# A change to a kernel

A Trainium2 kernel in Tile for eight cores. Each change is traced through the code before it is run; then its result is given, and at the end why.

## The inputs

From the reference program:

~~~python
kernel_name = 'mk_seq_preln_d1_jaxref_r4_826e3a'
_drawn_inputs = setup_float32
def setup_float32(seed: int=0):
    np.random.seed(seed)
    _w = jnp.asarray
    def _L0_attn_setup():
        import jax, jax.numpy as jnp
        import numpy as np
        import math
        B, N, E, D = (4, 2048, 256, 64)
        key = jax.random.key(0)
        kx, kq, kk, kv, ko = jax.random.split(key, 5)
        x = jax.random.normal(kx, (B, N, E), dtype=jnp.float32)
        wq = jnp.sign(jax.random.normal(kq, (D, E), dtype=jnp.float32)) / math.sqrt(E)
        wk = jnp.sign(jax.random.normal(kk, (D, E), dtype=jnp.float32)) / math.sqrt(E)
        wv = jnp.sign(jax.random.normal(kv, (D, E), dtype=jnp.float32)) / math.sqrt(E)
        wo = jnp.sign(jax.random.normal(ko, (E, D), dtype=jnp.float32)) / math.sqrt(D)
        return {'x': x, 'wq': wq, 'wk': wk, 'wv': wv, 'wo': wo}
    _L0_attn_in = _L0_attn_setup()
    def _L0_ffn_setup():
        import jax, jax.numpy as jnp
        import numpy as np
        import math
        BETA = 0.9
        THRESHOLD = 1.0
        NUM_STEPS = 5
        ALPHA = 2.0
        @jax.custom_vjp
        def spike_fn(u):
            return (u > 0).astype(u.dtype)
        def _spike_fwd(u):
            return (spike_fn(u), u)
        def _spike_bwd(u, g):
            s = jnp.pi / 2.0 * ALPHA * u
            return (g * (ALPHA / 2.0) / (1.0 + s * s),)
        spike_fn.defvjp(_spike_fwd, _spike_bwd)
        key = jax.random.key(0)
        k1, k2, k3 = jax.random.split(key, 3)
        n_embd = 256
        x = jax.random.normal(k1, (4, 512, n_embd), dtype=jnp.float32)
        W_fc = jax.random.normal(k2, (4 * n_embd, n_embd), dtype=jnp.float32) / math.sqrt(n_embd)
        W_proj = jax.random.normal(k3, (n_embd, 4 * n_embd), dtype=jnp.float32) / math.sqrt(4 * n_embd)
        return {'x': x, 'W_fc': W_fc, 'W_proj': W_proj}
    _L0_ffn_in = _L0_ffn_setup()
    _d = {'L0_attn_x': _L0_attn_in['x'], 'L0_attn_wq': _L0_attn_in['wq'], 'L0_attn_wk': _L0_attn_in['wk'], 'L0_attn_wv': _L0_attn_in['wv'], 'L0_attn_wo': _L0_attn_in['wo'], 'L0_ffn_W_fc': _L0_ffn_in['W_fc'], 'L0_ffn_W_proj': _L0_ffn_in['W_proj']}
    _x0 = _d['L0_attn_x']
    _d['L0_attn_x'] = jax.random.normal(jax.random.fold_in(jax.random.key(0), 1), (8, 1024, 256), dtype=_x0.dtype)
    del _x0
    return _d
def setup_float32(seed=0):
    import zlib
    import numpy as np
    out = dict(_drawn_inputs(seed))
    spreads = {}
    factors = {}
    for name, (base, spread) in spreads.items():
        noise = np.random.default_rng([zlib.crc32(name.encode()), seed]).standard_normal(out[name].shape)
        drawn = base * np.exp(spread * noise) if base else spread * noise
        out[name] = jnp.asarray(drawn.astype(out[name].dtype))
    for name, factor in factors.items():
        out[name] = (out[name] * factor).astype(out[name].dtype)
    return out
def setup_inputs():
    return {k: jnp.asarray(v).astype(jnp.bfloat16) for k, v in setup_float32(0).items()}
~~~

## The kernel

This version passes the check below.

~~~python
import math
from contextlib import ExitStack
import concourse.tile as tile
from concourse import mybir
from concourse.bass_types import dram_disjoint_views
from concourse.libnrt import logical_to_physical_core_id
from concourse.masks import make_identity
from concourse.replica_groups import PhysicalAddress, get_dma_mask_from_physical
BF = mybir.dt.bfloat16
F32 = mybir.dt.float32
ALU = mybir.AluOpType
ACT = mybir.ActivationFunctionType
AX = mybir.AxisListType
ENG = mybir.EngineType
N_TOK = 1024
E = 256
D = 64
F = 1024
NT = 8
NCH = 4
EPS = 1e-5
ROUNDS = [(j * E, E) for j in range(NT - 1)] + [(7 * E, 128), (7 * E + 128, 128)]
def spike_thresholds():
    s = sum(0.9**i for i in range(5))
    need = [1.0, 1.0 + 0.9, 1.0 + 0.81 + 1.0, 1.0 + 0.81 + 0.9 + 1.0, 1.0 + 0.729 + 0.81 + 0.9 + 1.0]
    return [v / s for v in need]
def input_shard_spec():
    return {"L0_attn_x": (("core_a", "core_b", "hbm"), None, None)}
def flat(ap):
    return ap.rearrange("p a b -> p (a b)")
def kernel(tc: tile.TileContext, ins: dict, outs: list) -> None:
    nc = tc.nc
    x, out = ins["L0_attn_x"], outs[0]
    xv = x[0].rearrange("(p j) e -> p j e", j=NT)
    views = dram_disjoint_views(out[:, :, :], len(ROUNDS))
    thr = spike_thresholds()
    with (
        tc.sbuf_pool(name="w", bufs=1) as wp,
        tc.sbuf_pool(name="work", bufs=2) as wk,
        tc.psum_pool(name="pu", bufs=2) as pu,
        tc.psum_pool(name="px", bufs=2) as px,
        tc.psum_pool(name="py", bufs=2) as py,
    ):
        recv = [wp.tile([128, 8, n], BF, name=f"recv{r}") for r, (_, n) in enumerate(ROUNDS)]
        x_sb = wp.tile([128, NT, E], BF, name="x")
        wkv_n = wp.tile([128, E], BF, name="wkv_n")
        wq_n = wp.tile([64, E], BF, name="wq_n")
        wo_n = wp.tile([128, 2, D], BF, name="wo_n")
        wfc_n = wp.tile([128, 8, E], BF, name="wfc_n")
        wpj_n = wp.tile([128, 2, F], BF, name="wpj_n")
        ident = wp.tile([128, 128], BF, name="ident")
        warm = wp.tile([128, 512], BF, name="warm")
        wkvT = wp.tile([128, 2, 129], BF, name="wkvT")
        wqT = wp.tile([128, 2, D], BF, name="wqT")
        woT = wp.tile([64, E], BF, name="woT")
        wom = wp.tile([64, 1], BF, name="wom")
        wkv_c = wp.tile([128, E], BF, name="wkv_c")
        wq_c = wp.tile([64, E], BF, name="wq_c")
        junk = wp.tile([128, E], BF, name="junk")
        sm = wp.tile([128, 4], F32, name="sm")
        one = wp.tile([128, 1], F32, name="one")
        xT = wp.tile([128, 2, N_TOK], BF, name="xT")
        ss1 = wp.tile([128, NT], F32, name="ss1")
        junk2 = wp.tile([128, E], BF, name="junk2")
        msq = wp.tile([128, NT], F32, name="msq")
        dev = wp.tile([128, NT], F32, name="dev")
        r2 = wp.tile([128, NT], F32, name="r2")
        r1 = wp.tile([128, NT], F32, name="r1")
        k_sb = wp.tile([128, NT, D], BF, name="k_sb")
        v_sb = wp.tile([128, NT, D], BF, name="v_sb")
        q_sb = wp.tile([128, NT, D + 1], BF, name="q_sb")
        qT = wp.tile([65, N_TOK], BF, name="qT")
        eT = wp.tile([64, D], BF, name="eT")
        u_raw = wp.tile([65, E], BF, name="u_raw")
        u_cen = wp.tile([65, E], BF, name="u_cen")
        u_mean = wp.tile([65, 1], BF, name="u_mean")
        negm2 = wp.tile([128, NT], F32, name="negm2")
        wfcT = wp.tile([128, 8, 2, 128], BF, name="wfcT")
        wpjT = wp.tile([128, 8, E], BF, name="wpjT")
        x1T = [wp.tile([128, 2, 256], BF, name=f"x1T{c}") for c in range(NCH)]
        x1f = [wp.tile([128, 2, E], BF, name=f"x1f{c}") for c in range(NCH)]
        ss2 = wp.tile([128, NT], F32, name="ss2")
        rr = wp.tile([128, NT], F32, name="rr")
        def bank(pool):
            return pool.tile([128, 1024 if pool is pu else 512], F32, name="bank_" + pool.name)
        with tc.manual_schedule(engines={ENG.PE, ENG.Activation, ENG.DVE, ENG.Pool}), ExitStack() as stack:
            nc.sync.dma_start(out=x_sb[:, 0:4, :], in_=xv[:, 0:4, :])
            nc.sync.dma_start(out=wkv_n[0:64, :], in_=ins["L0_attn_wk"][:, :])
            nc.sync.dma_start(out=wkv_n[64:128, :], in_=ins["L0_attn_wv"][:, :])
            nc.sync.dma_start(out=x_sb[:, 4:8, :], in_=xv[:, 4:8, :])
            nc.sync.dma_start(out=wq_n[:], in_=ins["L0_attn_wq"][:, :])
            nc.sync.dma_start(out=wo_n[:], in_=ins["L0_attn_wo"].rearrange("(c p) d -> p c d", p=128))
            nc.sync.dma_start(out=wfc_n[:], in_=ins["L0_ffn_W_fc"].rearrange("(j p) e -> p j e", p=128))
            nc.sync.dma_start(out=wpj_n[:], in_=ins["L0_ffn_W_proj"].rearrange("(c p) f -> p c f", p=128))
            make_identity(nc, ident[:])
            nc.vector.memset(warm[:], 0.0)
            nc.vector.memset(one[:], 1.0)
            nc.scalar.activation(sm[:, 3:4], one[:], ACT.Sqrt)
            nc.vector.memset(wkvT[:, :, 128:129], -1.0 / E)
            nc.vector.memset(u_raw[64:65, :], 0.0)
            nc.vector.memset(u_cen[64:65, :], 1.0)
            nc.vector.memset(u_mean[64:65, :], 1.0)
            collective = tc.collective(
                replica_groups=[list(range(8))], shared_outs=[t[:] for t in recv], sems=len(ROUNDS) + 1
            )
            cc = stack.enter_context(collective)
            def fill(ap, n):
                for _ in range(n):
                    nc.tensor.matmul(ap, warm[:, 0:128], warm[:], start=True, stop=True)
            xps = {}
            kv = {}
            def x_transpose(c):
                xps[c] = bank(px)
                if c == 0:
                    fill(xps[c][:], 5)
                ps = xps[c][:].bitcast(BF)
                for i in range(2):
                    for k in range(2):
                        o = (k * 2 + i) * 128
                        nc.tensor.transpose(ps[:, o : o + 128], x_sb[:, 2 * c + i, k * 128 : (k + 1) * 128], ident[:])
            def x_evac(c):
                s = slice(c * 256, (c + 1) * 256)
                src = xps[c][:].bitcast(BF)[:, 0:512].rearrange("p (k t) -> p k t", k=2)
                nc.vector.tensor_copy(xT[:, :, s], src)
            def x_square(j):
                if j in (6, 7):
                    nc.vector.tensor_tensor_reduce(
                        junk2[:], x_sb[:, j, :], x_sb[:, j, :], 1.0, 0.0, ALU.mult, ALU.add, ss1[:, j : j + 1]
                    )
                else:
                    nc.scalar.activation(junk[:], x_sb[:, j, :], ACT.Square, accum_out=ss1[:, j : j + 1])
            def project(c):
                h, o = c // 2, (c % 2) * 2
                if o == 0:
                    kv[h] = bank(pu)
                for i in range(2):
                    j = 2 * c + i
                    b = (o + i) * 256
                    for k in range(2):
                        nc.tensor.matmul(
                            kv[h][:, b : b + 129], xT[:, k, j * 128 : (j + 1) * 128], wkvT[:, k, :], start=(k == 0), stop=(k == 1)
                        )
            def half_view(h):
                return kv[h][:].rearrange("p (i n) -> p i n", i=4), slice(4 * h, 4 * h + 4)
            def half_stats(h):
                v, s = half_view(h)
                nc.scalar.activation(msq[:, s], v[:, :, 128], ACT.Square, scale=16.0)
                nc.vector.scalar_tensor_tensor(
                    dev[:, s], ss1[:, s], E * EPS, msq[:, s], op0=ALU.add, op1=ALU.subtract
                )
                nc.vector.reciprocal(r2[:, s], dev[:, s])
            def half_k(h):
                v, s = half_view(h)
                nc.scalar.copy(k_sb[:, s, :], v[:, :, 0:D])
                nc.scalar.copy(q_sb[:, s, D], v[:, :, 128])
            def half_v(h):
                v, s = half_view(h)
                nc.vector.tensor_tensor(
                    v_sb[:, s, :], v[:, :, D : 2 * D], r2[:, s].unsqueeze(2).to_broadcast([128, 4, D]), op=ALU.mult
                )
            def half_r(h):
                s = slice(4 * h, 4 * h + 4)
                nc.scalar.activation(r1[:, s], r2[:, s], ACT.Sqrt)
            wps = bank(py)
            wpb = wps[:].bitcast(BF)
            x_transpose(0)
            x_transpose(1)
            for j in range(4):
                x_square(j)
            nc.scalar.activation(junk[0:64, :], wq_n[:], ACT.Copy, accum_out=sm[0:64, 1:2])
            x_square(4)
            x_square(5)
            nc.gpsimd.tensor_scalar(wq_c[:], wq_n[:], float(E), sm[0:64, 1:2], op0=ALU.mult, op1=ALU.subtract)
            nc.vector.reduce_sum(sm[:, 0:1], wkv_n[:], axis=AX.X)
            x_evac(0)
            nc.vector.tensor_scalar(wkv_c[:], wkv_n[:], float(E), sm[:, 0:1], op0=ALU.mult, op1=ALU.subtract)
            x_evac(1)
            for k in range(2):
                nc.tensor.transpose(wpb[:, k * 128 : (k + 1) * 128], wkv_c[:, k * 128 : (k + 1) * 128], ident[:])
            x_square(6)
            nc.vector.tensor_copy(wkvT[:, :, 0:128], wpb[:, 0:256].rearrange("p (k n) -> p k n", k=2))
            x_square(7)
            x_transpose(2)
            project(0)
            x_transpose(3)
            x_evac(2)
            x_evac(3)
            project(1)
            half_stats(0)
            half_k(0)
            project(2)
            project(3)
            half_v(0)
            for k in range(2):
                nc.tensor.transpose(wpb[0:64, 512 + k * 128 : 512 + (k + 1) * 128], wo_n[:, k, :], ident[:])
            for k in range(2):
                nc.tensor.transpose(wpb[:, 256 + k * 64 : 256 + (k + 1) * 64], wq_c[:, k * 128 : (k + 1) * 128], ident[0:64, 0:64])
            half_stats(1)
            nc.vector.tensor_copy(flat(wqT[:]), wpb[:, 256:384])
            half_k(1)
            half_v(1)
            half_r(0)
            nc.scalar.activation(woT[:], wpb[0:64, 512:768], ACT.Copy, accum_out=sm[0:64, 2:3])
            nc.gpsimd.tensor_scalar(wom[:], sm[0:64, 2:3], -1.0 / E, None, op0=ALU.mult)
            wfps = bank(pu)[:].bitcast(BF)
            def wfc_transpose(f):
                for k in range(2):
                    o = (f * 2 + k) * 128
                    nc.tensor.transpose(wfps[:, o : o + 128], wfc_n[:, f, k * 128 : (k + 1) * 128], ident[:])
            def wfc_evac(f, n, copy):
                copy(wfcT[:, f : f + n].rearrange("p a b c -> p (a b c)"), wfps[:, f * 256 : (f + n) * 256])
            for f in range(4):
                wfc_transpose(f)
            wfc_evac(0, 2, nc.scalar.copy)
            half_r(1)
            qps = bank(px)
            for j in range(NT):
                for k in range(2):
                    nc.tensor.matmul(
                        qps[:, j * D : (j + 1) * D], xT[:, k, j * 128 : (j + 1) * 128], wqT[:, k, :], start=(k == 0), stop=(k == 1)
                    )
            eu = bank(px)
            for j in range(NT):
                nc.tensor.matmul(eu[0:64, 0:64], v_sb[:, j, :], k_sb[:, j, :], start=(j == 0), stop=(j == NT - 1))
            def q_scale(h):
                s = slice(4 * h, 4 * h + 4)
                nc.vector.tensor_tensor(
                    q_sb[:, s, 0:D],
                    qps[:, h * 256 : (h + 1) * 256].rearrange("p (i d) -> p i d", i=4),
                    r1[:, s].unsqueeze(2).to_broadcast([128, 4, D]),
                    op=ALU.mult,
                )
            qtp = [bank(py), None]
            def q_transpose(j):
                if j == 4:
                    qtp[1] = bank(py)
                ps = qtp[j // 4][:].bitcast(BF)
                o = (j % 4) * 128
                nc.tensor.transpose(ps[0:65, o : o + 128], q_sb[:, j, :], ident[:])
            def q_evac(j, n):
                ps = qtp[j // 4][:].bitcast(BF)
                o = (j % 4) * 128
                nc.scalar.copy(qT[:, j * 128 : (j + n) * 128], ps[0:65, o : o + n * 128])
            def wpj_transpose(g):
                ps = bank(py)[:].bitcast(BF)
                for i in range(4):
                    for k in range(2):
                        f = 4 * g + i
                        o = (i * 2 + k) * 128
                        nc.tensor.transpose(ps[:, o : o + 128], wpj_n[:, k, f * 128 : (f + 1) * 128], ident[:])
                return ps
            q_scale(0)
            for f in (4, 5):
                wfc_transpose(f)
            nc.scalar.activation(eT[:], eu[0:64, 0:64], ACT.Copy, scale=math.sqrt(3.0 / D) * 2.0**-12)
            q_scale(1)
            q_transpose(0)
            q_transpose(1)
            nc.tensor.matmul(eu[0:64, 64 : 64 + E], eT[:], woT[:], start=True, stop=True)
            nc.tensor.matmul(eu[0:64, 320:321], eT[:], wom[:], start=True, stop=True)
            q_evac(0, 2)
            nc.vector.tensor_scalar(u_cen[0:64, :], eu[0:64, 64 : 64 + E], eu[0:64, 320:321], None, op0=ALU.add)
            for f in (6, 7):
                wfc_transpose(f)
            for j in range(4, NT):
                q_transpose(j)
            wfc_evac(2, 2, nc.scalar.copy)
            nc.scalar.copy(u_raw[0:64, :], eu[0:64, 64 : 64 + E])
            nc.scalar.copy(u_mean[0:64, :], eu[0:64, 320:321])
            xa = {}
            us = {}
            hs = {}
            ys = {}
            yb = {}
            mk = {}
            def attn(c):
                a, b = bank(px), bank(px)
                for k in range(2):
                    nc.tensor.matmul(
                        a[:, k * 256 : (k + 1) * 256],
                        u_cen[:, k * 128 : (k + 1) * 128],
                        qT[:, c * 256 : (c + 1) * 256],
                        start=True,
                        stop=True,
                    )
                xa[c] = a, b
                for i in range(2):
                    j = 2 * c + i
                    nc.tensor.matmul(
                        b[:, i * 256 : (i + 1) * 256], qT[:, j * 128 : (j + 1) * 128], u_raw[:], start=True, stop=True
                    )
            def x1_transposed(c):
                a = xa[c][0]
                step = 1 if c == 0 else 2
                for k in range(0, 2, step):
                    nc.vector.tensor_tensor(
                        x1T[c][:, k : k + step, :],
                        a[:, k * 256 : (k + step) * 256].rearrange("p (k t) -> p k t", k=step),
                        xT[:, k : k + step, c * 256 : (c + 1) * 256],
                        op=ALU.add,
                    )
            ats = {}
            def attn_evac(c):
                ats[c] = wk.tile([128, 512], F32, name="at")
                nc.scalar.copy(ats[c][:], xa[c][1][:])
            def resid(j):
                c, i = j // 2, j % 2
                nc.gpsimd.tensor_tensor(x1f[c][:, i, :], ats[c][:, i * E : (i + 1) * E], x_sb[:, j, :], op=ALU.add)
            def stats2(j):
                c, i = j // 2, j % 2
                nc.scalar.activation(
                    junk[:], x1f[c][:, i, :], ACT.Square, bias=negm2[:, j : j + 1], accum_out=ss2[:, j : j + 1]
                )
            def rr2(c):
                s = slice(2 * c, 2 * c + 2)
                nc.vector.tensor_scalar(rr[:, s], ss2[:, s], 1.0 / E, EPS, op0=ALU.mult, op1=ALU.add)
                nc.vector.reciprocal(rr[:, s], rr[:, s])
            def ffn1(c, g, pieces=1):
                if g == 0:
                    hs[c] = wk.tile([128, 8, 256], BF, name="hs")
                u = bank(pu)
                def mm(k, i):
                    nc.tensor.matmul(
                        u[:, i * 256 : (i + 1) * 256],
                        wfcT[:, 4 * g + i, k, :],
                        x1T[c][:, k, :],
                        start=(k == 0 and i % 2 == 0),
                        stop=(k == 1 and i % 2 == 1),
                    )
                if c == 0 and g == 0:
                    for k in range(2):
                        for i in range(4):
                            mm(k, i)
                else:
                    for h in range(2):
                        for k in range(2):
                            for i in range(2):
                                mm(k, 2 * h + i)
                ru = wk.tile([128, 1024], BF, name="ru")
                w = 1024 // pieces
                for p in range(pieces):
                    nc.scalar.activation(ru[:, p * w : (p + 1) * w], u[:, p * w : (p + 1) * w], ACT.Relu)
                return ru
            def square(c, g, ru, pieces=1):
                h = flat(hs[c][:, 4 * g : 4 * g + 4, :])
                w = 1024 // pieces
                for p in range(pieces):
                    s = slice(p * w, (p + 1) * w)
                    nc.vector.tensor_tensor(h[:, s], ru[:, s], ru[:, s], op=ALU.mult)
            def ffn2(c, i, c0=0, n=E):
                y = bank(py)
                for f in range(8):
                    nc.tensor.matmul(
                        y[:, 0:n], hs[c][:, f, i * 128 : (i + 1) * 128], wpjT[:, f, c0 : c0 + n], start=(f == 0), stop=(f == 7)
                    )
                if i == 0:
                    yb[c] = wk.tile([128, 2, E], BF, name="yb")
                j = 2 * c + i
                nc.scalar.activation(yb[c][:, i, c0 : c0 + n], y[:, 0:n], ACT.Copy, scale=rr[:, j : j + 1])
            def masks(j, c0=0, n=E):
                m = [wk.tile([128, n], BF, name=f"m{k}_{n}") for k in range(5)]
                for k in range(5):
                    nc.vector.tensor_scalar(
                        m[k][:], yb[j // 2][:, j % 2, c0 : c0 + n], thr[k], 0.2, op0=ALU.is_gt, op1=ALU.mult
                    )
                return m
            def count(j):
                m = masks(j)
                nc.gpsimd.tensor_tensor(m[0][:], m[0][:], x1f[j // 2][:, j % 2, :], op=ALU.add)
                nc.gpsimd.tensor_tensor(m[0][:], m[0][:], m[1][:], op=ALU.add)
                nc.vector.tensor_tensor(m[2][:], m[2][:], m[3][:], op=ALU.add)
                return m
            def count2(m):
                nc.vector.tensor_tensor(m[2][:], m[2][:], m[4][:], op=ALU.add)
            def count3(j, m):
                nc.vector.tensor_tensor(recv[j][:, 0, :], m[0][:], m[2][:], op=ALU.add)
            def sum_pe(r, j, m, c0=0, n=E):
                acc = bank(px)
                for k in range(6):
                    src = x1f[j // 2][:, j % 2, c0 : c0 + n] if k == 0 else m[k - 1][:]
                    nc.tensor.matmul(acc[:, 0:n], ident[:], src, start=(k == 0), stop=(k == 5))
                nc.scalar.copy(recv[r][:, 0, :], acc[:, 0:n])
            def send(r):
                c0, n = ROUNDS[r]
                of = views[r].rearrange("r (p j) e -> p r (j e)", j=NT)
                for arm in tc.SwitchCoreId([ENG.Pool, ENG.SP]):
                    rank = arm.logical % 8
                    base = arm.logical - rank
                    me = arm.pa.phys
                    node = arm.node_id_4
                    dst = logical_to_physical_core_id(base, node)
                    if rank:
                        pa = PhysicalAddress.from_phys(dst, node_id=node)
                        mask = get_dma_mask_from_physical(me, dst)
                        cc.remote_dma(
                            recv[r][:, rank, :],
                            recv[r][:, 0, :],
                            remote_sem=cc.sems[r],
                            pid=pa.pnc,
                            routing_id=pa.rid,
                            dma_engine_mask=mask,
                            local_sem=cc.sems[len(ROUNDS)],
                        )
                        if r == len(ROUNDS) - 1:
                            cc.wait_inc(
                                cc.sems[len(ROUNDS)],
                                len(ROUNDS) * mask.bit_count(),
                                acquire_for_writing=[t[:, 0, :] for t in recv],
                                block_collective=True,
                            )
                    else:
                        if r == 0:
                            cc.wait_entry_barrier(synchronizes=[t[:] for t in recv])
                        num = sum(
                            get_dma_mask_from_physical(logical_to_physical_core_id(base + s, node), me).bit_count()
                            for s in range(1, 8)
                        )
                        nc.sync.dma_start(out=of[:, 0, c0 : c0 + n], in_=recv[r][:, 0, :])
                        cc.wait_inc(cc.sems[r], num, acquire=[recv[r][:, 1:8, :]])
                        nc.sync.dma_start(out=of[:, 1:8, c0 : c0 + n], in_=recv[r][:, 1:8, :])
            def mean2():
                mp = bank(py)
                for j in range(NT):
                    nc.tensor.matmul(mp[:, j : j + 1], qT[:, j * 128 : (j + 1) * 128], u_mean[:], start=True, stop=True)
                nc.vector.tensor_copy(negm2[:], mp[:, 0:NT])
            attn(0)
            x1_transposed(0)
            for j in (2, 3):
                q_transpose(j)
            q_evac(2, 2)
            q_evac(4, 4)
            wfc_evac(4, 4, nc.vector.tensor_copy)
            attn_evac(0)
            resid(0)
            ru = ffn1(0, 0)
            resid(1)
            attn(1)
            x1_transposed(1)
            square(0, 0, ru)
            wps = wpj_transpose(0)
            nc.vector.tensor_copy(flat(wpjT[:, 0:4]), wps[:])
            attn_evac(1)
            ru = ffn1(0, 1)
            mean2()
            wps = wpj_transpose(1)
            nc.vector.tensor_copy(flat(wpjT[:, 4:8]), wps[:])
            square(0, 1, ru)
            stats2(0)
            resid(2)
            stats2(1)
            rr2(0)
            resid(3)
            for c in (1, 2):
                for g in range(2):
                    j = 2 * c - 3 + g
                    if j >= 0:
                        m = count(j)
                    ru = ffn1(c, g)
                    if g == 0:
                        attn(c + 1)
                        x1_transposed(c + 1)
                    stats2(2 * c + g)
                    if g == 1:
                        rr2(c)
                        attn_evac(c + 1)
                    if j >= 0:
                        count2(m)
                    square(c, g, ru)
                    if c == 2 and g == 0:
                        resid(5)
                    if g == 1:
                        resid(2 * c + 2)
                    if j >= 0:
                        count3(j, m)
                        send(j)
                    ffn2(c - 1, g)
            resid(7)
            m = count(3)
            ru = ffn1(3, 0)
            stats2(6)
            stats2(7)
            count2(m)
            square(3, 0, ru)
            count3(3, m)
            send(3)
            ffn2(2, 0)
            ru = ffn1(3, 1, pieces=2)
            m = count(4)
            square(3, 1, ru, pieces=2)
            count2(m)
            rr2(3)
            count3(4, m)
            send(4)
            ffn2(2, 1)
            m = count(5)
            ffn2(3, 0)
            count2(m)
            m6 = masks(6)
            count3(5, m)
            send(5)
            ffn2(3, 1, 0, 128)
            m7 = masks(7, 0, 128)
            ffn2(3, 1, 128, 128)
            sum_pe(6, 6, m6)
            send(6)
            sum_pe(7, 7, m7, 0, 128)
            send(7)
            m7 = masks(7, 128, 128)
            sum_pe(8, 7, m7, 128, 128)
            send(8)
~~~

## The check

Each version is built for the chip and then run in the instruction-level simulator with its race detector on. The run must end, and the outputs must be finite and agree with the reference within bounds. A version can fail by a data race, a semaphore race, a deadlock, NaN or inf, wrong values, a read of memory that it has not written, or a refusal by the build. The simulator fills memory that was never written with NaN and refuses most reads of bytes that still belong to an earlier tile. Tile gives a tile its slot at its first write; tiles of one tag take their slots in the order in which the code first writes them, while other ready work may be reordered; a deadlock over slots is found when the kernel is built.

## Change 1, to the kernel above

~~~diff
--- before.py
+++ after.py
@@ -19,7 +19,7 @@
 NT = 8
 NCH = 4
 EPS = 1e-5
-ROUNDS = [(j * E, E) for j in range(NT - 1)] + [(7 * E, 128), (7 * E + 128, 128)]
+ROUNDS = [(j * E, E) for j in range(NT)]
 def spike_thresholds():
     s = sum(0.9**i for i in range(5))
     need = [1.0, 1.0 + 0.9, 1.0 + 0.81 + 1.0, 1.0 + 0.81 + 0.9 + 1.0, 1.0 + 0.729 + 0.81 + 0.9 + 1.0]
@@ -74,6 +74,7 @@
         u_raw = wp.tile([65, E], BF, name="u_raw")
         u_cen = wp.tile([65, E], BF, name="u_cen")
         u_mean = wp.tile([65, 1], BF, name="u_mean")
+        um = wp.tile([64, 1], F32, name="um")
         negm2 = wp.tile([128, NT], F32, name="negm2")
         wfcT = wp.tile([128, 8, 2, 128], BF, name="wfcT")
         wpjT = wp.tile([128, 8, E], BF, name="wpjT")
@@ -85,9 +86,9 @@
             return pool.tile([128, 1024 if pool is pu else 512], F32, name="bank_" + pool.name)
         with tc.manual_schedule(engines={ENG.PE, ENG.Activation, ENG.DVE, ENG.Pool}), ExitStack() as stack:
             nc.sync.dma_start(out=x_sb[:, 0:4, :], in_=xv[:, 0:4, :])
-            nc.sync.dma_start(out=wkv_n[0:64, :], in_=ins["L0_attn_wk"][:, :])
-            nc.sync.dma_start(out=wkv_n[64:128, :], in_=ins["L0_attn_wv"][:, :])
+            nc.scalar.dma_start(out=wkv_n[0:64, :], in_=ins["L0_attn_wk"][:, :])
             nc.sync.dma_start(out=x_sb[:, 4:8, :], in_=xv[:, 4:8, :])
+            nc.scalar.dma_start(out=wkv_n[64:128, :], in_=ins["L0_attn_wv"][:, :])
             nc.sync.dma_start(out=wq_n[:], in_=ins["L0_attn_wq"][:, :])
             nc.sync.dma_start(out=wo_n[:], in_=ins["L0_attn_wo"].rearrange("(c p) d -> p c d", p=128))
             nc.sync.dma_start(out=wfc_n[:], in_=ins["L0_ffn_W_fc"].rearrange("(j p) e -> p j e", p=128))
@@ -165,27 +166,26 @@
             wpb = wps[:].bitcast(BF)
             x_transpose(0)
             x_transpose(1)
+            x_square(7)
             for j in range(4):
                 x_square(j)
-            nc.scalar.activation(junk[0:64, :], wq_n[:], ACT.Copy, accum_out=sm[0:64, 1:2])
-            x_square(4)
+            x_evac(0)
+            x_evac(1)
+            nc.vector.tensor_scalar(junk2[:], wkv_n[:], 1.0, 0.0, op0=ALU.mult, op1=ALU.add, accum_out=sm[:, 0:1])
+            x_transpose(2)
+            x_square(6)
+            nc.vector.tensor_scalar(wkv_c[:], wkv_n[:], float(E), sm[:, 0:1], op0=ALU.mult, op1=ALU.subtract)
             x_square(5)
-            nc.gpsimd.tensor_scalar(wq_c[:], wq_n[:], float(E), sm[0:64, 1:2], op0=ALU.mult, op1=ALU.subtract)
-            nc.vector.reduce_sum(sm[:, 0:1], wkv_n[:], axis=AX.X)
-            x_evac(0)
-            nc.vector.tensor_scalar(wkv_c[:], wkv_n[:], float(E), sm[:, 0:1], op0=ALU.mult, op1=ALU.subtract)
-            x_evac(1)
             for k in range(2):
                 nc.tensor.transpose(wpb[:, k * 128 : (k + 1) * 128], wkv_c[:, k * 128 : (k + 1) * 128], ident[:])
-            x_square(6)
-            nc.vector.tensor_copy(wkvT[:, :, 0:128], wpb[:, 0:256].rearrange("p (k n) -> p k n", k=2))
-            x_square(7)
-            x_transpose(2)
-            project(0)
             x_transpose(3)
             x_evac(2)
+            nc.scalar.activation(junk[0:64, :], wq_n[:], ACT.Copy, accum_out=sm[0:64, 1:2])
+            nc.gpsimd.tensor_scalar(wq_c[:], wq_n[:], float(E), sm[0:64, 1:2], op0=ALU.mult, op1=ALU.subtract)
+            nc.vector.tensor_copy(wkvT[:, :, 0:128], wpb[:, 0:256].rearrange("p (k n) -> p k n", k=2))
+            project(0)
+            project(1)
             x_evac(3)
-            project(1)
             half_stats(0)
             half_k(0)
             project(2)
@@ -200,19 +200,21 @@
             half_k(1)
             half_v(1)
             half_r(0)
-            nc.scalar.activation(woT[:], wpb[0:64, 512:768], ACT.Copy, accum_out=sm[0:64, 2:3])
-            nc.gpsimd.tensor_scalar(wom[:], sm[0:64, 2:3], -1.0 / E, None, op0=ALU.mult)
+            half_r(1)
             wfps = bank(pu)[:].bitcast(BF)
+            wpps = bank(pu)[:].bitcast(BF)
             def wfc_transpose(f):
                 for k in range(2):
                     o = (f * 2 + k) * 128
                     nc.tensor.transpose(wfps[:, o : o + 128], wfc_n[:, f, k * 128 : (k + 1) * 128], ident[:])
             def wfc_evac(f, n, copy):
                 copy(wfcT[:, f : f + n].rearrange("p a b c -> p (a b c)"), wfps[:, f * 256 : (f + n) * 256])
-            for f in range(4):
-                wfc_transpose(f)
-            wfc_evac(0, 2, nc.scalar.copy)
-            half_r(1)
+            def wpj_transpose(f):
+                for k in range(2):
+                    o = (f * 2 + k) * 128
+                    nc.tensor.transpose(wpps[:, o : o + 128], wpj_n[:, k, f * 128 : (f + 1) * 128], ident[:])
+            def wpj_evac(f, n, copy):
+                copy(flat(wpjT[:, f : f + n]), wpps[:, f * 256 : (f + n) * 256])
             qps = bank(px)
             for j in range(NT):
                 for k in range(2):
@@ -241,32 +243,31 @@
                 ps = qtp[j // 4][:].bitcast(BF)
                 o = (j % 4) * 128
                 nc.scalar.copy(qT[:, j * 128 : (j + n) * 128], ps[0:65, o : o + n * 128])
-            def wpj_transpose(g):
-                ps = bank(py)[:].bitcast(BF)
-                for i in range(4):
-                    for k in range(2):
-                        f = 4 * g + i
-                        o = (i * 2 + k) * 128
-                        nc.tensor.transpose(ps[:, o : o + 128], wpj_n[:, k, f * 128 : (f + 1) * 128], ident[:])
-                return ps
+            nc.scalar.activation(woT[:], wpb[0:64, 512:768], ACT.Copy, accum_out=sm[0:64, 2:3])
+            nc.gpsimd.tensor_scalar(wom[:], sm[0:64, 2:3], -1.0 / E, None, op0=ALU.mult)
+            for f in range(4):
+                wfc_transpose(f)
             q_scale(0)
-            for f in (4, 5):
-                wfc_transpose(f)
             nc.scalar.activation(eT[:], eu[0:64, 0:64], ACT.Copy, scale=math.sqrt(3.0 / D) * 2.0**-12)
-            q_scale(1)
-            q_transpose(0)
-            q_transpose(1)
             nc.tensor.matmul(eu[0:64, 64 : 64 + E], eT[:], woT[:], start=True, stop=True)
             nc.tensor.matmul(eu[0:64, 320:321], eT[:], wom[:], start=True, stop=True)
+            for j in range(4):
+                q_transpose(j)
+            wfc_evac(0, 2, nc.scalar.copy)
+            q_scale(1)
+            nc.vector.tensor_scalar(u_cen[0:64, 0:128], eu[0:64, 64:192], eu[0:64, 320:321], None, op0=ALU.add)
             q_evac(0, 2)
-            nc.vector.tensor_scalar(u_cen[0:64, :], eu[0:64, 64 : 64 + E], eu[0:64, 320:321], None, op0=ALU.add)
-            for f in (6, 7):
+            nc.scalar.copy(um[0:64, :], eu[0:64, 320:321])
+            nc.scalar.activation(u_cen[0:64, 128:256], eu[0:64, 192:320], ACT.Identity, bias=um[0:64, :])
+            for f in range(4, 8):
                 wfc_transpose(f)
             for j in range(4, NT):
                 q_transpose(j)
-            wfc_evac(2, 2, nc.scalar.copy)
+            wfc_evac(2, 2, nc.vector.tensor_copy)
             nc.scalar.copy(u_raw[0:64, :], eu[0:64, 64 : 64 + E])
             nc.scalar.copy(u_mean[0:64, :], eu[0:64, 320:321])
+            for f in range(4):
+                wpj_transpose(f)
             xa = {}
             us = {}
             hs = {}
@@ -303,9 +304,8 @@
             def attn_evac(c):
                 ats[c] = wk.tile([128, 512], F32, name="at")
                 nc.scalar.copy(ats[c][:], xa[c][1][:])
-            def resid(j):
-                c, i = j // 2, j % 2
-                nc.gpsimd.tensor_tensor(x1f[c][:, i, :], ats[c][:, i * E : (i + 1) * E], x_sb[:, j, :], op=ALU.add)
+            def resid(c):
+                nc.gpsimd.tensor_tensor(flat(x1f[c][:]), ats[c][:], flat(x_sb[:, 2 * c : 2 * c + 2, :]), op=ALU.add)
             def stats2(j):
                 c, i = j // 2, j % 2
                 nc.scalar.activation(
@@ -347,22 +347,25 @@
                 for p in range(pieces):
                     s = slice(p * w, (p + 1) * w)
                     nc.vector.tensor_tensor(h[:, s], ru[:, s], ru[:, s], op=ALU.mult)
-            def ffn2(c, i, c0=0, n=E):
-                y = bank(py)
-                for f in range(8):
+            def ffn2_part(c, i, f0, f1):
+                if f0 == 0:
+                    ys[c, i] = bank(py)
+                for f in range(f0, f1):
                     nc.tensor.matmul(
-                        y[:, 0:n], hs[c][:, f, i * 128 : (i + 1) * 128], wpjT[:, f, c0 : c0 + n], start=(f == 0), stop=(f == 7)
-                    )
+                        ys[c, i][:, 0:E], hs[c][:, f, i * 128 : (i + 1) * 128], wpjT[:, f, :], start=(f == 0), stop=(f == 7)
+                    )
+            def y_evac(c, i):
                 if i == 0:
                     yb[c] = wk.tile([128, 2, E], BF, name="yb")
                 j = 2 * c + i
-                nc.scalar.activation(yb[c][:, i, c0 : c0 + n], y[:, 0:n], ACT.Copy, scale=rr[:, j : j + 1])
-            def masks(j, c0=0, n=E):
-                m = [wk.tile([128, n], BF, name=f"m{k}_{n}") for k in range(5)]
+                nc.scalar.activation(yb[c][:, i, :], ys[c, i][:, 0:E], ACT.Copy, scale=rr[:, j : j + 1])
+            def ffn2(c, i):
+                ffn2_part(c, i, 0, 8)
+                y_evac(c, i)
+            def masks(j):
+                m = [wk.tile([128, E], BF, name=f"m{k}") for k in range(5)]
                 for k in range(5):
-                    nc.vector.tensor_scalar(
-                        m[k][:], yb[j // 2][:, j % 2, c0 : c0 + n], thr[k], 0.2, op0=ALU.is_gt, op1=ALU.mult
-                    )
+                    nc.vector.tensor_scalar(m[k][:], yb[j // 2][:, j % 2, :], thr[k], 0.2, op0=ALU.is_gt, op1=ALU.mult)
                 return m
             def count(j):
                 m = masks(j)
@@ -374,12 +377,12 @@
                 nc.vector.tensor_tensor(m[2][:], m[2][:], m[4][:], op=ALU.add)
             def count3(j, m):
                 nc.vector.tensor_tensor(recv[j][:, 0, :], m[0][:], m[2][:], op=ALU.add)
-            def sum_pe(r, j, m, c0=0, n=E):
+            def sum_pe(j, m):
                 acc = bank(px)
                 for k in range(6):
-                    src = x1f[j // 2][:, j % 2, c0 : c0 + n] if k == 0 else m[k - 1][:]
-                    nc.tensor.matmul(acc[:, 0:n], ident[:], src, start=(k == 0), stop=(k == 5))
-                nc.scalar.copy(recv[r][:, 0, :], acc[:, 0:n])
+                    src = x1f[j // 2][:, j % 2, :] if k == 0 else m[k - 1][:]
+                    nc.tensor.matmul(acc[:, 0:E], ident[:], src, start=(k == 0), stop=(k == 5))
+                nc.scalar.copy(recv[j][:, 0, :], acc[:, 0:E])
             def send(r):
                 c0, n = ROUNDS[r]
                 of = views[r].rearrange("r (p j) e -> p r (j e)", j=NT)
@@ -425,31 +428,27 @@
                 nc.vector.tensor_copy(negm2[:], mp[:, 0:NT])
             attn(0)
             x1_transposed(0)
-            for j in (2, 3):
-                q_transpose(j)
+            for f in range(4, 8):
+                wpj_transpose(f)
             q_evac(2, 2)
+            wfc_evac(4, 4, nc.vector.tensor_copy)
             q_evac(4, 4)
-            wfc_evac(4, 4, nc.vector.tensor_copy)
+            ru = ffn1(0, 0)
+            wpj_evac(0, 4, nc.vector.tensor_copy)
+            attn(1)
+            wpj_evac(4, 4, nc.vector.tensor_copy)
             attn_evac(0)
             resid(0)
-            ru = ffn1(0, 0)
-            resid(1)
-            attn(1)
             x1_transposed(1)
             square(0, 0, ru)
-            wps = wpj_transpose(0)
-            nc.vector.tensor_copy(flat(wpjT[:, 0:4]), wps[:])
-            attn_evac(1)
             ru = ffn1(0, 1)
             mean2()
-            wps = wpj_transpose(1)
-            nc.vector.tensor_copy(flat(wpjT[:, 4:8]), wps[:])
+            attn_evac(1)
+            resid(1)
             square(0, 1, ru)
             stats2(0)
-            resid(2)
             stats2(1)
             rr2(0)
-            resid(3)
             for c in (1, 2):
                 for g in range(2):
                     j = 2 * c - 3 + g
@@ -462,49 +461,47 @@
                     stats2(2 * c + g)
                     if g == 1:
                         rr2(c)
+                    else:
                         attn_evac(c + 1)
                     if j >= 0:
                         count2(m)
                     square(c, g, ru)
-                    if c == 2 and g == 0:
-                        resid(5)
-                    if g == 1:
-                        resid(2 * c + 2)
+                    if g == 0:
+                        resid(c + 1)
                     if j >= 0:
                         count3(j, m)
                         send(j)
                     ffn2(c - 1, g)
-            resid(7)
             m = count(3)
             ru = ffn1(3, 0)
             stats2(6)
             stats2(7)
             count2(m)
             square(3, 0, ru)
+            rr2(3)
+            ffn2(2, 0)
             count3(3, m)
             send(3)
-            ffn2(2, 0)
+            ffn2(2, 1)
+            m = count(4)
             ru = ffn1(3, 1, pieces=2)
-            m = count(4)
+            count2(m)
             square(3, 1, ru, pieces=2)
-            count2(m)
-            rr2(3)
             count3(4, m)
             send(4)
-            ffn2(2, 1)
             m = count(5)
-            ffn2(3, 0)
             count2(m)
-            m6 = masks(6)
+            ffn2_part(3, 0, 0, 4)
+            ffn2_part(3, 1, 0, 4)
+            ffn2_part(3, 0, 4, 8)
+            y_evac(3, 0)
+            ffn2_part(3, 1, 4, 8)
+            y_evac(3, 1)
             count3(5, m)
             send(5)
-            ffn2(3, 1, 0, 128)
-            m7 = masks(7, 0, 128)
-            ffn2(3, 1, 128, 128)
-            sum_pe(6, 6, m6)
+            m6 = masks(6)
+            m7 = masks(7)
+            sum_pe(6, m6)
             send(6)
-            sum_pe(7, 7, m7, 0, 128)
+            sum_pe(7, m7)
             send(7)
-            m7 = masks(7, 128, 128)
-            sum_pe(8, 7, m7, 128, 128)
-            send(8)
~~~

### Trace

1. Hunks in order.
 - `ROUNDS` becomes eight entries of width 256. `recv`, `views`, and `sems=len(ROUNDS) + 1` (10 to 9) follow.
 - New tile `um` [64, 1] F32.
 - The wk and wv loads move to `nc.scalar.dma_start`.
 - Prologue: the order of `x_square`, `x_evac`, `x_transpose` and `project` changes. `reduce_sum` becomes a `tensor_scalar` with `accum_out=sm[:, 0:1]`. The `wq_c` work moves later.
 - `half_r(1)` moves up. A second `pu` tile `wpps` takes the W_proj transposes, which used `py` before.
 - `woT`, `wom`, the `q_transpose` calls and the `u_cen` halves are rearranged.
 - `resid` works on a whole chunk. `ffn2` splits into `ffn2_part` and `y_evac`. `masks` and `sum_pe` lose their column arguments.
 - The main loop and tail are reordered. The last send is `send(7)`.

2. `ROUNDS` and semaphores. Entries r = 0, 3, 7 are (0, 256), (768, 256), (1792, 256), so columns 0 to 2047 of the (j e) row are covered once. The sends are j = 0..2 in the loop (j = 2c-3+g gives -1, 0, 1, 2), then 3, 4, 5, 6, 7. That is eight sends for eight semaphores, plus `cc.sems[8]` as the local one. At r = 7 the local wait is 8 × `mask.bit_count()`, and eight remote DMAs raised it. The counts agree.

3. Loads on the ACT queue. Do the two weight halves still arrive before use? They write `wkv_n[0:64]` and `wkv_n[64:128]`, and the reader is the DVE `tensor_scalar`. Tile places semaphores on those tile accesses, and the Trainium skill allows plain DMAs from ACT through hardware descriptor generation. This closes.

4. New accumulation: `tensor_scalar(junk2[:], wkv_n[:], 1.0, 0.0, op0=ALU.mult, op1=ALU.add, accum_out=sm[:, 0:1])`. The sum goes to an F32 column and only the throwaway output is bf16. With scalar 0.0 and add, the accumulated value is the row sum whether op1 is elementwise or the reduction. `junk2` is otherwise used only by DVE squares. `wkv_c` reads `sm[:, 0:1]` afterwards on DVE.

5. Prologue: who writes each column of `ss1`? The tile is [128, 8], and only `x_square(j)` writes it, at `ss1[:, j : j + 1]`. The calls after the change, in order:
 - `x_square(7)` (DVE) writes column 7.
 - `for j in range(4): x_square(j)` (ACT) writes columns 0, 1, 2, 3.
 - `x_square(6)` (DVE) writes column 6.
 - `x_square(5)` (ACT) writes column 5.
 The old sequence had `x_square(4)` between the `wq_n` activation and `x_square(5)`, and the hunk deletes it. No `+` line restores it. The loop header is context, still `range(4)`, and the body of `x_square` is unchanged. Could another line fill column 4? No memset or other output names `ss1`. Column 4 has no writer.

6. The readers. `half_stats(0)` takes `s = slice(0, 4)`, all written. `half_stats(1)` takes `s = slice(4, 8)` and executes `scalar_tensor_tensor(dev[:, s], ss1[:, s], E * EPS, msq[:, s], ...)`. It reads ss1 columns 4, 5, 6, 7. Column 4 is 4 bytes per partition that nothing has written. `ss1` lives in `w`, with `bufs=1` and its own name, so no earlier tile left finite data there; the bytes hold the simulator's NaN fill. From there `r2[:, 4]`, `v_sb[:, 4, :]`, `eu` and every output would be NaN.

7. Could something stop the run before `half_stats(1)`? `px` first: `x_transpose(2)` takes the slot of chunk 0. Its reader `x_evac(0)` follows `x_square(7)` on DVE and waits for nothing later on PE. `x_transpose(3)` takes chunk 1's slot after `x_evac(1)`. `project(0)` reads xT chunk 0 and `wkvT`, which is copied after the two `wkv_c` transposes, both ahead of it on PE. `project(2)` and `project(3)` need `x_evac(2)` and `x_evac(3)`, which sit on DVE before `half_stats(0)`. No cycle.

8. Slot cycles found at build time, `pu`. The order is kv0, kv1, wfps, wpps, u(0,0), u(0,1). wfps waits for `half_k(0)` and `half_v(0)`, wpps for `half_k(1)` and `half_v(1)`, all independent of later PE work. u(0,0) waits for `wfc_evac(4, 4)`, whose transposes precede `attn(0)` on PE. On DVE only `x1_transposed(0)` and earlier work stand before it. u(0,1) waits for `wpj_evac(4, 4)`, whose transposes precede `ffn1(0, 0)`. Closed. Width: f = 7 ends at column 2048 of bf16, exactly the 4096-byte tile.

9. `py`: wps, qtp[0], qtp[1], mp, then the ys tiles. qtp[1] needs the wps reader `woT`, which is ahead of `eT` on ACT. mp needs `q_evac(2, 2)`, which precedes the relu of `ffn1(0, 0)`. ys(3,0) and ys(3,1) interleave over two slots, with ys(2,0) and ys(2,1) already evacuated. Closed.

10. `px` later on. `attn(0)` takes the slots of qps, read last by `q_scale(1)`, and eu, read last by the `u_mean` copy. Neither needs attention output. `attn(1)` waits for `attn_evac(0)`, which follows the relu of `ffn1(0, 0)` on ACT; those matmuls precede `attn(1)` on PE. `attn_evac(c + 1)` at g = 0 frees `b` before the next `attn`. Closed.

11. Work tags. `m0..m4` have two slots: `masks(6)` takes those of `count(4)`, the last of them released by `count3(4, m)`, and `masks(7)` those of `count(5)`, the last of them released by `count3(5, m)`. `hs[2]` waits for `ffn2(0, 1)`, issued at c = 1, g = 1. `rr2(3)` follows `stats2(6)` and `stats2(7)`. No block is seen.

12. `um` is written by ACT on partitions 0 to 63 before ACT's `Identity` reads it as bias. `u_cen` columns 0:128 come from DVE and 128:256 from ACT, both adding the same mean term. The readers of one PSUM bank on two engines are serialized by Tile's bank tracking. `resid(c)` flattens two tokens and reads `ats[c]` in the same order. No fault.

13. Weighing. Slots, counts and the tail appear sound. The certain fault, on every schedule, is that `ss1[:, 4:5]` has lost its only writer while `half_stats(1)` still reads it. It comes early in the run, before any send. The first event is the read of never-written bytes; NaN (E) is what those bytes carry onward, so E is the close alternative. The forecast is failure at this read.

Verdict before the run: it reads memory that it has not written, or goes out of bounds (chance of passing: 2 in 100).

### Result

The version read memory that it had not written, or went out of bounds.

~~~text
concourse.bass_interp.WorkerFailure: Worker process crashed during simulation: 1 (exit code 1), 2 (exit code 1), 3 (exit code 1), 4 (exit code 1), 5 (exit code 1), 6 (exit code 1), 7 (exit code 1), 8 (exit code 1)
Worker 1 raised RuntimeError: Attempt to read data for sbuf tensor ss1_135 (id: 32) accessed memory that's partially uninitialized
(The other workers' errors are in this exception's `raised`, and on stderr.)
~~~

## Trying a fix

Steps 5 and 6 found it. The message names sbuf tensor `ss1_135`, partially uninitialized: `ss1` column 4, which `half_stats(1)` reads after the change dropped `x_square(4)`. The repair restores that call on the scalar engine, before `x_square(5)`, keeping the new prologue order; no other column lacks a writer.

~~~diff
--- before.py
+++ after.py
@@ -176,4 +176,5 @@
             x_square(6)
             nc.vector.tensor_scalar(wkv_c[:], wkv_n[:], float(E), sm[:, 0:1], op0=ALU.mult, op1=ALU.subtract)
+            x_square(4)
             x_square(5)
             for k in range(2):
~~~

With the call back, columns 0 to 7 of `ss1` each have one writer ahead of the `half_stats` that reads them. It needs only `x_sb`, already loaded for its neighbours, and reuses `junk` on the same engine, so it adds no slot wait. The remaining risk is a fault behind the crash: the new `accum_out` sum, the split `u_cen`, or the interleaved tail. Steps 7 to 12 trace no such fault. Chance of passing: 91 in 100.

The patched version passed the check.

The pass confirms that restoring `x_square(4)` was enough. The patch cures the fault: the sum of squares for column 4 is computed again on ACT, and the change's other lines all stay. It gives up nothing of the change. Widening `for j in range(4)` to `range(5)` would mend it too. The run tested the change's hunks together, so none is proven alone, and the patched version was not run on a chip.

## Why change 1 failed

The rule that decides the case, from the check and its message, is that bytes nothing has written may not be read by a DVE instruction such as this `scalar_tensor_tensor`. Before the change, the full set of eight `x_square` calls protected `half_stats(1)`, each j from 0 to 7 once.

A chip would be harmed too (not run). By the code, whatever lay in column 4 would stand in for the sum of squares of those tokens in `dev` and so in `r2`. `v_sb[:, 4, :]` would carry it into `eu`, which sums over all eight j and feeds all outputs of that core.

The trace in hindsight. The forecast was right. Step 5 decided it by listing the calls left, and step 6 tied the missing column to its reader; both hold. The result settles that the read check stops the run before the NaN named in steps 6 and 13 could be reported. The slot and cycle checks of steps 7 to 11, the new accumulation of step 4 and the semaphore counts of step 2 are consistent with the pass of the patched version, which keeps all those lines. That pass shows nothing about a chip.

To carry over. When a change reorders per-column calls that fill one statistics tile, list the columns written after the change and compare them with the slice that each reader takes.
